# A change to a kernel

A Trainium2 kernel in raw Bass. Each change is traced through the code before it is run; then its result is given, and at the end why.

## The inputs

From the reference program:

~~~python
kernel_name = 'mk_cond_resid_d4_seqx_r4_d2e8c6'
~~~

The reference program's inputs, by name, type and shape:

~~~text
x: float32 [64, 64, 1024]
itok_B_0_15: int32 [64]
itok_B_0_2: int32 [64]
itok_B_0_7: int32 [64]
L0_cond_weights: float32 [16, 64, 64]
L1_cond_W: float32 [1024, 1024]
L1_cond_lora_A: float32 [5, 1024, 32]
L1_cond_lora_B_w: float32 [1024, 32]
L2_cond_weight: float32 [16, 1024, 1024]
L3_cond_W: float32 [1024, 1024]
L3_cond_Wr: float32 [8, 1024]
L3_cond_A: float32 [8, 16, 1024]
L3_cond_B: float32 [8, 1024, 16]
~~~

## The kernel

This version passes the check below. Parts that the changes do not touch are left out, as marked.

~~~python
from contextlib import ExitStack
import concourse.bass as bass
from concourse import mybir
ALU = mybir.AluOpType
ACT = mybir.ActivationFunctionType
F32 = mybir.dt.float32
F32R = mybir.dt.float32r
F16 = mybir.dt.float16
I32 = mybir.dt.int32
U32 = mybir.dt.uint32
X = mybir.AxisListType.X
ABSMAX = bass.bass_isa.ReduceOp.absmax
P = 128
EXPONENT = 0x7F800000
HI, LO = 0, 1
PASSES = [(HI, HI), (HI, LO), (LO, HI)]
TOP = 14
SCALE_MAX = 2.0 ** 60
WCHUNK = 2048
def cond_stack_kernel(nc, x, ids, W0, W1, A1, B1, W2, W3, A3, B3, shape_consts, out):
    B, C, D = x.shape
    NT = B * C // P
    K = D // P
    R1 = B1.shape[0]
    NL = A1.shape[2] // R1
    N1 = A1.shape[2]
    NE = A3.shape[2] - P
    N3 = A3.shape[2]
    RE = P // NE
    WN = K * D
    BANK = 512
    HALVES = D // BANK
    assert 2 * C == P and NT * 2 == B
    with ExitStack() as ctx:
        def sb(name, shape, dt):
            return ctx.enter_context(nc.sbuf_tensor(name, shape, dt))
        def ps(name, shape, dt):
            return ctx.enter_context(nc.psum_tensor(name, shape, dt))
        def sem(name):
            return ctx.enter_context(nc.semaphore(name))
        w1 = sb("w1", [P, 2, WN], F16)
        w3 = sb("w3", [P, 2, WN], F16)
        w2 = sb("w2", [P, 2 * 2 * WN], F16)
        raw = sb("raw", [P, WN], F32)
        a1 = sb("a1", [P, 2, K * N1], F16)
        a3 = sb("a3", [P, 2, K * N3], F16)
# ... lines 47 to 50 left out
        xin, x1, x2, x3 = (xs[:, i, :] for i in range(4))
        parts = sb("parts", [P, 2, D], F16)
        xT = [sb(f"x{n}T", [P, 2, K, P], F16) for n in (1, 2, 3)]
# ... lines 54 to 59 left out
        expo = sb("expo", [P, 3], F32)
# ... lines 61 to 63 left out
        inv3 = sb("inv3", [P, 1], F32)
        NW = 6
        W1_, A1_, W3_, A3_, SLOT = 0, 1, 2, 3, 4
        partmax = sb("partmax", [P, WN // WCHUNK], F32)
        wmax = sb("wmax", [P, 2], F32)
        wall = sb("wall", [P, 1], F32)
        onecol = sb("onecol", [P, 1], F32)
        wexpo = sb("wexpo", [P, 1], F32)
        wflip = sb("wflip", [P, 1], F32)
        wscale = sb("wscale", [P, NW], F32)
# ... lines 74 to 94 left out
        def in_parts(rows, cols, dt=F32):
            at, scratch_end[0] = scratch_end[0], scratch_end[0] + cols
            assert scratch_end[0] <= D
            return scratch[0:rows, at:at + cols].bitcast(dt)
# ... lines 99 to 105 left out
        before = in_parts(B, B)
# ... lines 107 to 112 left out
        VARIANT, N_1, N_2, R_1, R_2, AD_1, AD_2, SL_1, SL_2, NCTL = range(10)
        ctlf = raw[0:1, 0:NCTL * (NT + 1)].rearrange("p (n t) -> p n t", n=NCTL)
        ctl = sb("ctl", [1, NCTL, NT + 1], I32)
# ... lines 116 to 121 left out
        a1raw = xs[:, 1:4, :].rearrange("p a d -> p (a d)")[:, 0:K * N1]
        a3raw = xs[:, 1:4, :].rearrange("p a d -> p (a d)")[:, K * N1:K * (N1 + N3)]
        w1raw = w2[:, 2 * WN:4 * WN].bitcast(F32)
# ... lines 125 to 127 left out
        psZ = ps("psZ", [P, D], F32)
        psT = ps("psT", [P, 2, K, P], F16)
        psS = ps("psS", [P, BANK], F32)
        psU = ps("psU", [P, BANK], F32)
        ids_loaded = sem("ids_loaded")
        b1_loaded, b3_loaded = sem("b1_loaded"), sem("b3_loaded")
        a_loaded = [sem("a1_loaded"), sem("a3_loaded")]
        w1_loaded = [sem(f"w1_loaded{c}") for c in range(WN // WCHUNK)]
        raw_loaded = [sem(f"raw_loaded{c}") for c in range(WN // WCHUNK)]
# ... lines 137 to 144 left out
        wmax_ready = sem("wmax_ready")
        wall_ready = sem("wall_ready")
        wscale_ready = sem("wscale_ready")
        partmax_ready = sem("partmax_ready")
        fixed_hi, fixed_lo = sem("fixed_hi"), sem("fixed_lo")
        b_chain = sem("b_chain")
        b1_ready, b3_ready = sem("b1_ready"), sem("b3_ready")
        whi_ready = sem("whi_ready")
        wlo_ready = sem("wlo_ready")
        wprep_chain = sem("wprep_chain")
        tile_whi = sem("tile_whi")
        tile_wlo = sem("tile_wlo")
        l0_done, l1_done, l2_done, l3_done = (sem(f"l{n}_done") for n in range(4))
        la1_done, la3_done = sem("la1_done"), sem("la3_done")
        xT_done = [sem(f"x{n}T_done") for n in (1, 2, 3)]
        lowT_done, hgT_done = sem("lowT_done"), sem("hgT_done")
        x_ready = [sem(f"x{n}_ready") for n in (1, 2, 3)]
# ... lines 162 to 164 left out
        xT_copied = [sem(f"x{n}T_copied") for n in (1, 2, 3)]
# ... lines 166 to 172 left out
        low_chain = sem("low_chain")
        NCHUNK = WN // WCHUNK
        AT_A1, AT_A3, AT_W1 = 0, 1, 2
        def at_adapter(prior, later):
            return prior + (4 if later else 3)
        def at_w3(prior):
            return prior + 3
        def split_before(prior):
            return prior * NCHUNK + NCHUNK
        def raw_before(prior, later):
            return prior + 1 if later else prior
        SMALL_CHUNKS = 2
        block = ctx.enter_context(nc.Block())
        @block.sync
        def _(sp):
            def load_x(u, batch_of):
                if not (isinstance(u, int) and u == 0):
                    sp.wait_ge(x_ready[0], u)
                for h in range(2):
                    b = batch_of(h)
                    rows = slice(h * C, h * C + C)
                    sp.dma_start(xin[rows, :], x[bass.ds(b, 1)].rearrange("b c d -> (b c) d")
                                 ).then_inc(x_loaded, 16)
            def load_w0(u, adapter_of):
                for h in range(2):
                    rows = slice(h * C, h * C + C)
                    sp.dma_start(w0[rows, rows], W0[bass.ds(adapter_of(h), 1)].rearrange("a c d -> (a c) d")
                                 ).then_inc(w0_loaded, 16)
            def tile_loads(u):
                load_x(u, lambda h: sp.value_load(batch[0:1, bass.ds(2 * u + h, 1)], min_val=0, max_val=B - 1))
                load_w0(u, lambda h: sp.value_load(w0id[0:1, bass.ds(2 * u + h, 1)], min_val=0, max_val=W2.shape[0] - 1))
            def load_adapter(u, which, later=True):
                flag, r, ad = ((N_1, R_1, AD_1), (N_2, R_2, AD_2))[which]
                n = sp.value_load(ctl[0:1, flag, bass.ds(u, 1)], min_val=0, max_val=1)
                prior = sp.value_load(ctl[0:1, r, bass.ds(u, 1)], min_val=0, max_val=W2.shape[0] - 1)
                a = sp.value_load(ctl[0:1, ad, bass.ds(u, 1)], min_val=0, max_val=W2.shape[0] - 1)
                with sp.If(n > 0):
                    for c in range(NCHUNK):
                        cols = slice(c * WCHUNK, c * WCHUNK + WCHUNK)
                        if later or which:
                            sp.wait_ge(whi_ready, split_before(prior) - NCHUNK + c + 1)
                            sp.wait_ge(wlo_ready, split_before(prior) - NCHUNK + c + 1)
                        sp.dma_start(raw[:, cols], W2[bass.ds(a, 1)].rearrange("a p n -> (a p) n")[:, cols]
                                     ).then_inc(raw_loaded[c], 16)
            def load_w3():
                prior = sp.value_load(ctl[0:1, R_2, 0:1], min_val=0, max_val=1)
                for c in range(NCHUNK):
                    cols = slice(c * WCHUNK, c * WCHUNK + WCHUNK)
                    sp.wait_ge(whi_ready, split_before(prior) + c + 1)
                    sp.wait_ge(wlo_ready, split_before(prior) + c + 1)
                    sp.dma_start(raw[:, cols], W3[:, cols]).then_inc(raw_loaded[c], 16)
            def store(u):
                sp.wait_ge(out_ready, u + 1)
                for h in range(2):
                    b = sp.value_load(batch[0:1, bass.ds(2 * u + h, 1)], min_val=0, max_val=B - 1)
                    sp.dma_start(out[bass.ds(b, 1)].rearrange("b c d -> (b c) d"), x3[h * C:h * C + C, :]
                                 ).then_inc(stored, 16)
# ... lines 230 to 232 left out
            sp.dma_start(consts[:, :], shape_consts).then_inc(ids_loaded, 16)
            sp.dma_start(a1raw, A1.rearrange("p k n -> p (k n)")).then_inc(a_loaded[0], 16)
            sp.dma_start(a3raw, A3.rearrange("p k n -> p (k n)")).then_inc(a_loaded[1], 16)
            for c in range(NCHUNK):
                cols = slice(c * WCHUNK, c * WCHUNK + WCHUNK)
                sp.dma_start(w1raw[:, cols], W1[:, cols]).then_inc(w1_loaded[c], 16)
            sp.wait_ge(ctl_ready, 1)
            tile_loads(0)
            load_adapter(0, 0, later=False)
            for i in range(3):
                sp.dma_start(b1raw[i * R1:i * R1 + R1, :], B1).then_inc(b1_loaded, 16)
            sp.dma_start(b3raw, B3).then_inc(b3_loaded, 16)
            load_adapter(0, 1, later=False)
            tile_loads(1)
            load_w3()
            sp.wait_ge(fixed_hi, SMALL_CHUNKS + NCHUNK)
            sp.wait_ge(fixed_lo, SMALL_CHUNKS + NCHUNK)
            load_adapter(1, 0)
            load_adapter(1, 1)
            with sp.Fori(1, NT - 1) as t:
                tile_loads(t + 1)
                load_adapter(t + 1, 0)
                store(t - 1)
                load_adapter(t + 1, 1)
            store(NT - 2)
            store(NT - 1)
            sp.wait_ge(stored, 32 * NT)
# ... lines 260 to 268 left out
            def new_adapters(u, later):
                for which in range(2):
                    flag, r = ((N_1, R_1), (N_2, R_2))[which]
                    n = pool.value_load(ctl[0:1, flag, bass.ds(u, 1)], min_val=0, max_val=1)
                    prior = pool.value_load(ctl[0:1, r, bass.ds(u, 1)], min_val=0, max_val=NT)
                    with pool.If(n > 0):
                        over_partitions(at_adapter(prior, later))
# ... lines 276 to 284 left out
        def _(act):
            def high_parts(chunks, src, dst, n, scale_ap, done):
                for c in chunks:
                    at, m = c * WCHUNK, min(n, c * WCHUNK + WCHUNK)
                    nc.scalar.activation(dst(at, m), src[:, at:m], ACT.Copy, scale=scale_ap).then_inc(done, 1)
            def new_adapter(u, which, chunks, later):
                flag, r, sl = ((N_1, R_1, SL_1), (N_2, R_2, SL_2))[which]
                n = act.value_load(ctl[0:1, flag, bass.ds(u, 1)], min_val=0, max_val=1)
                prior = act.value_load(ctl[0:1, r, bass.ds(u, 1)], min_val=0, max_val=NT)
                slot = act.value_load(ctl[0:1, sl, bass.ds(u, 1)], min_val=0, max_val=1)
                with act.If(n > 0):
                    act.wait_ge(wscale_ready, at_adapter(prior, later) + 1)
                    high_parts(chunks, raw, lambda c, m: w2[:, bass.ds(slot * (2 * WN) + c, m - c)], WN,
                               wscale[:, bass.ds(slot + SLOT, 1)], whi_ready)
            def high_part(n, u):
                act.wait_ge(scale_ready[n], u + 1)
                nc.scalar.activation(parts[:, HI, :], (x1, x2, x3)[n], ACT.Copy, scale=scale[:, n:n + 1]
                                     ).then_inc(hi_ready[n], 1)
            def copy_transposed(n, u):
                act.wait_ge(xT_done[n], u + 1)
                nc.scalar.copy(xT[n][:, HI], psT[:, HI])
                nc.scalar.copy(xT[n][:, LO], psT[:, LO]).then_inc(xT_copied[n], 1)
            def copy_lowT(u):
                act.wait_ge(lowT_done, u + 1)
                nc.scalar.copy(lowT[:, :], psU[0:3 * R1, 0:P]).then_inc(lowT_copied, 1)
            def copy_hgT(u):
                act.wait_ge(hgT_done, u + 1)
                nc.scalar.copy(hgT[:, :, :], psU[:, 0:2 * P].rearrange("p (a n) -> p a n", a=2)).then_inc(hgT_copied, 1)
            def gate_exp(u):
                act.wait_ge(top_ready, u + 1)
                nc.scalar.activation(g[:, 0:1], top8[:, 1:2], ACT.Exp, bias=nmax[:, 0:1]).then_inc(exp_ready, 1)
            def tile_step(t, first, last):
                if not first:
                    copy_transposed(2, t - 1)
                    new_adapter(t, 0, [2], True)
                copy_lowT(t)
                if not first:
                    new_adapter(t, 0, [3], True)
                    new_adapter(t, 1, range(NCHUNK), True)
                else:
                    new_adapter(0, 0, range(NCHUNK), False)
                    new_adapter(0, 1, range(NCHUNK), False)
                act.drain().then_inc(tile_whi, 1)
                act.wait_ge(*((xT_done[0], 1) if first else (xT_done[2], t)))
                high_part(1, t)
                if not first:
                    gate_exp(t - 1)
                copy_transposed(1, t)
                if not last:
                    high_part(0, t + 1)
                if not first:
                    copy_hgT(t - 1)
                if not last:
                    copy_transposed(0, t + 1)
                if first:
                    act.wait_ge(wscale_ready, at_w3(act.value_load(ctl[0:1, R_2, 0:1], min_val=0, max_val=1) + 1) + 1)
                    high_parts(range(NCHUNK), raw, lambda c, m: w3[:, HI, c:m], WN, wscale[:, W3_:W3_ + 1], fixed_hi)
                high_part(2, t)
                if not last:
                    new_adapter(t + 1, 0, [0, 1], True)
            act.wait_ge(wscale_ready, AT_A1 + 1)
            high_parts([0], a1raw, lambda c, m: a1[:, HI, c:m], K * N1, wscale[:, A1_:A1_ + 1], fixed_hi)
            act.wait_ge(wscale_ready, AT_A3 + 1)
            high_parts([0], a3raw, lambda c, m: a3[:, HI, c:m], K * N3, wscale[:, A3_:A3_ + 1], fixed_hi)
            act.wait_ge(wscale_ready, AT_W1 + 1)
            high_parts(range(NCHUNK), w1raw, lambda c, m: w1[:, HI, c:m], WN, wscale[:, W1_:W1_ + 1], whi_ready)
            act.wait_ge(ctl_ready, 1)
            high_part(0, 0)
            copy_transposed(0, 0)
            tile_step(0, True, False)
            with act.Fori(1, NT - 1) as t:
                tile_step(t, False, False)
# ... lines 357 to 361 left out
        def _(dve):
            def scale_from(maxima, e, f, chain, base):
                nc.vector.tensor_scalar(f.bitcast(I32), maxima.bitcast(I32), EXPONENT, EXPONENT,
                                        ALU.bitwise_and, ALU.bitwise_xor).then_inc(chain, 1)
                nc.vector.tensor_scalar(e.bitcast(I32), maxima.bitcast(I32), EXPONENT, None,
                                        ALU.bitwise_and).then_inc(chain, 1)
                dve.wait_ge(chain, base + 2)
            WLINKS = 4
            def weight_scale(i, col, src, n, loaded):
                for c, (semaphore, value) in enumerate(loaded):
                    at, m = c * WCHUNK, min(n, c * WCHUNK + WCHUNK)
                    dve.wait_ge(semaphore, value)
                    last = nc.vector.tensor_reduce(partmax[:, c:c + 1], src[:, at:m], X, ALU.max,
                                                   apply_absolute_value=True)
                last.then_inc(partmax_ready, 1)
                dve.wait_ge(partmax_ready, i + 1)
                nc.vector.tensor_reduce(wmax[:, 0:1], partmax[:, 0:len(loaded)], X, ALU.max).then_inc(wmax_ready, 1)
                dve.wait_ge(wall_ready, i + 1)
                base = i * WLINKS
                scale_from(wall[:, 0:1], wexpo[:, :], wflip[:, :], wprep_chain, base)
                at = bass.ds(col, 1)
                nc.vector.tensor_scalar(winv[:, at], wexpo[:, :], 2.0 ** TOP / SCALE_MAX, 2.0 ** -TOP,
                                        ALU.max, ALU.mult).then_inc(wprep_chain, 1)
                nc.vector.tensor_scalar(winvtop[:, at], wexpo[:, :], 2.0 ** TOP / SCALE_MAX, 2.0 ** (-2 * TOP),
                                        ALU.max, ALU.mult).then_inc(wprep_chain, 1)
                nc.vector.tensor_scalar(wscale[:, at], wflip[:, :], 2.0 ** (TOP - 1), SCALE_MAX,
                                        ALU.mult, ALU.min).then_inc(wscale_ready, 1)
            def low_parts(i, src, hi, lo, n, scale_ap, hi_done, hi_base, lo_done):
                dve.wait_ge(wprep_chain, i * WLINKS + WLINKS)
                dve.wait_ge(wscale_ready, i + 1)
                for j, c in enumerate(range(0, n, WCHUNK)):
                    m = min(n, c + WCHUNK)
                    dve.wait_ge(hi_done, hi_base + j + 1)
                    nc.vector.scalar_tensor_tensor(out=lo(c, m), in0=src[:, c:m], scalar=scale_ap, in1=hi(c, m),
                                                   op0=ALU.mult, op1=ALU.subtract).then_inc(lo_done, 1)
            def raw_chunks(before):
                return [(semaphore, before * 16 + 16) for semaphore in raw_loaded]
            def adapter_event(u, which, body, later=True):
                flag, r, sl = ((N_1, R_1, SL_1), (N_2, R_2, SL_2))[which]
                n = dve.value_load(ctl[0:1, flag, bass.ds(u, 1)], min_val=0, max_val=1)
                prior = dve.value_load(ctl[0:1, r, bass.ds(u, 1)], min_val=0, max_val=NT)
                slot = dve.value_load(ctl[0:1, sl, bass.ds(u, 1)], min_val=0, max_val=1)
                with dve.If(n > 0):
                    body(prior, slot, later)
            def adapter_scale(prior, slot, later):
                weight_scale(at_adapter(prior, later), slot + SLOT, raw, WN, raw_chunks(raw_before(prior, later)))
            def adapter_low(prior, slot, later):
                low_parts(at_adapter(prior, later), raw, lambda c, m: w2[:, bass.ds(slot * (2 * WN) + c, m - c)],
                          lambda c, m: w2[:, bass.ds(slot * (2 * WN) + (WN + c), m - c)], WN,
                          wscale[:, bass.ds(slot + SLOT, 1)], whi_ready, split_before(prior), wlo_ready)
            def adapter_both(prior, slot, later):
                adapter_scale(prior, slot, later)
                adapter_low(prior, slot, later)
            def new_adapters(u, later=True):
                adapter_event(u, 0, adapter_low, later)
                adapter_event(u, 1, adapter_both, later)
                dve.drain().then_inc(tile_wlo, 1)
            ROWLINKS = (4, 6, 5)
            def split_rows(n, u):
                src = (x1, x2, x3)[n]
                base = u * ROWLINKS[n]
                dve.wait_ge(x_ready[n], u + 1)
                nc.vector.tensor_reduce(rowmax[:, n:n + 1], src, X, ALU.max, apply_absolute_value=True
                                        ).then_inc(scale_chain[n], 1)
                dve.wait_ge(scale_chain[n], base + 1)
                e, f = expo[:, n:n + 1], flip[:, n:n + 1]
                scale_from(rowmax[:, n:n + 1], e, f, scale_chain[n], base + 1)
                nc.vector.tensor_scalar(scale[:, n:n + 1], f, 2.0 ** (TOP - 1), SCALE_MAX,
                                        ALU.mult, ALU.min).then_inc(scale_ready[n], 1)
                if n == 1:
                    nc.vector.tensor_tensor(w2inv[:, 0:1], winvtop[:, SLOT:SLOT + 1], notslot[:, bass.ds(u, 1)],
                                            ALU.mult).then_inc(scale_chain[n], 1)
                    dve.wait_ge(scale_chain[n], base + 4)
                    nc.vector.scalar_tensor_tensor(out=w2inv[:, 1:2], in0=winvtop[:, SLOT + 1:SLOT + 2],
                                                   scalar=tok[:, 2, bass.ds(u, 1)], in1=w2inv[:, 0:1],
                                                   op0=ALU.mult, op1=ALU.add).then_inc(scale_chain[n], 1)
                    dve.wait_ge(scale_chain[n], base + 5)
                by = (winvtop[:, W1_:W1_ + 1], w2inv[:, 1:2], winvtop[:, W3_:W3_ + 1])[n]
                nc.vector.tensor_scalar(unscale[:, n:n + 1], e, 2.0 ** TOP / SCALE_MAX, by,
                                        ALU.max, ALU.mult).then_inc(scale_chain[n], 1)
                if n == 2:
                    nc.vector.tensor_scalar(inv3[:, :], e, 2.0 ** TOP / SCALE_MAX, winvtop[:, A3_:A3_ + 1],
                                            ALU.max, ALU.mult).then_inc(scale_chain[n], 1)
                dve.wait_ge(hi_ready[n], u + 1)
                dve.wait_ge(scale_ready[n], u + 1)
                dve.wait_ge(scale_chain[n], base + ROWLINKS[n])
                nc.vector.scalar_tensor_tensor(out=parts[:, LO, :], in0=src, scalar=scale[:, n:n + 1],
                                               in1=parts[:, HI, :], op0=ALU.mult, op1=ALU.subtract
                                               ).then_inc(lo_ready[n], 1)
            def make_x1(u):
                dve.wait_ge(l0_done, u + 1)
                nc.vector.tensor_tensor(x1, psZ[:, :], xin, ALU.add).then_inc(x_ready[0], 1)
                split_rows(0, u)
            def make_x2(u):
                dve.wait_ge(l1_done, u + 1)
                nc.vector.scalar_tensor_tensor(out=x2, in0=psY[:, :], scalar=unscale[:, 0:1], in1=x1,
                                               op0=ALU.mult, op1=ALU.add).then_inc(x_ready[1], 1)
                split_rows(1, u)
            def make_x3(u, first):
                dve.wait_ge(l2_done, u + 1)
                if not first:
                    dve.wait_ge(stored, u * 32)
                nc.vector.scalar_tensor_tensor(out=x3, in0=psZ[:, :], scalar=unscale[:, 1:2], in1=x2,
                                               op0=ALU.mult, op1=ALU.add).then_inc(x_ready[2], 1)
                split_rows(2, u)
            def make_out(u):
                dve.wait_ge(l3_done, u + 1)
                nc.vector.scalar_tensor_tensor(out=x3, in0=psY[:, :], scalar=unscale[:, 2:3], in1=x3,
                                               op0=ALU.mult, op1=ALU.add).then_inc(out_ready, 1)
            def make_low(u):
                dve.wait_ge(la1_done, u + 1)
                nc.vector.scalar_tensor_tensor(
                    out=lowm[:, :, :], in0=psS[:, 0:N1].rearrange("p (l r) -> p r l", l=NL), scalar=c1[:, 0:1],
                    in1=lmask[:, bass.ds(u, 1), :].to_broadcast([P, R1, NL]),
                    op0=ALU.mult, op1=ALU.mult).then_inc(low_masked, 1)
                dve.wait_ge(low_masked, u + 1)
                nc.vector.tensor_reduce(low[:, :], lowm[:, :, :], X, ALU.add).then_inc(low_chain, 1)
                dve.wait_ge(low_chain, u * 2 + 1)
                nc.vector.tensor_copy(lowp[:, 2, :], low[:, :])
                nc.vector.tensor_copy(lowp[:, 0, :], low[:, :]).then_inc(low_chain, 1)
                dve.wait_ge(low_chain, u * 2 + 2)
                nc.vector.tensor_tensor(lowp[:, 1, :], low[:, :], lowp[:, 0, :].bitcast(F32), ALU.subtract
                                        ).then_inc(low_ready, 1)
            GLINKS = 11
            def make_gates(u):
                base = u * GLINKS
                nc.vector.tensor_scalar(lbias[:, :], iotae, tok[:, 1, bass.ds(u, 1)], 5.0, ALU.is_equal, ALU.mult
                                        ).then_inc(gate_chain, 1)
                dve.wait_ge(gate_chain, base + 1)
                dve.wait_ge(la3_done, u + 1)
                nc.vector.scalar_tensor_tensor(out=logits[:, :], in0=psS[:, P:N3], scalar=inv3[:, 0:1],
                                               in1=lbias[:, :],
                                               op0=ALU.mult, op1=ALU.add).then_inc(gate_chain, 1)
                dve.drain()
                nc.vector.max(top8[:, :], logits[:, :]).then_inc(gate_chain, 1)
                dve.wait_ge(gate_chain, base + 3)
                nc.vector.tensor_scalar(nmax[:, :], top8[:, 0:1], -1.0, None, ALU.mult).then_inc(top_ready, 1)
                nc.vector.max_index(topi[:, :], top8[:, :], logits[:, :]).then_inc(gate_chain, 1)
                dve.wait_ge(gate_chain, base + 4)
                nc.vector.tensor_copy(topf[:, :], topi[:, :]).then_inc(gate_chain, 1)
                dve.wait_ge(exp_ready, u + 1)
                nc.vector.tensor_scalar(g[:, 1:2], g[:, 0:1], 1.0, None, ALU.add).then_inc(gate_chain, 1)
                dve.wait_ge(gate_chain, base + 6)
                nc.vector.reciprocal(g[:, 2:3], g[:, 1:2]).then_inc(gate_chain, 1)
                dve.wait_ge(gate_chain, base + 7)
                nc.vector.tensor_scalar(g[:, 3:4], g[:, 2:3], g[:, 0:1], c3[:, 0:1], ALU.mult, ALU.mult
                                        ).then_inc(gate_chain, 1)
                nc.vector.tensor_scalar(gates[:, 0, :], iotae, topf[:, 0:1], g[:, 2:3], ALU.is_equal, ALU.mult
                                        ).then_inc(gate_chain, 1)
                dve.wait_ge(gate_chain, base + 9)
                nc.vector.tensor_scalar(gates[:, 1, :], iotae, topf[:, 1:2], g[:, 3:4], ALU.is_equal, ALU.mult
                                        ).then_inc(gate_chain, 1)
                dve.wait_ge(gate_chain, base + 10)
                nc.vector.scalar_tensor_tensor(out=gates[:, 0, :], in0=gates[:, 0, :], scalar=c3[:, 0:1],
                                               in1=gates[:, 1, :], op0=ALU.mult, op1=ALU.add
                                               ).then_inc(gate_chain, 1)
                dve.wait_ge(gate_chain, base + 11)
                nc.vector.tensor_tensor(hg[:, :].rearrange("p (e r) -> p e r", e=NE),
                                        psS[:, 0:P].rearrange("p (e r) -> p e r", e=NE),
                                        gates[:, 0, :].unsqueeze(2).to_broadcast([P, NE, RE]),
                                        ALU.mult).then_inc(hg_chain, 1)
                dve.wait_ge(hg_chain, u * 2 + 1)
                nc.vector.tensor_copy(hgp[:, HI, :], hg[:, :]).then_inc(hg_chain, 1)
                dve.wait_ge(hg_chain, u * 2 + 2)
                nc.vector.tensor_tensor(hgp[:, LO, :], hg[:, :], hgp[:, HI, :].bitcast(F32), ALU.subtract
                                        ).then_inc(hg_ready, 1)
            def tile_step(t, first, last):
                make_x2(t)
                if not first:
                    make_gates(t - 1)
                if not last:
                    make_x1(t + 1)
                if first:
                    prepare_w3()
                if not last:
                    adapter_event(t + 1, 0, adapter_scale)
                if not first:
                    make_out(t - 1)
                make_x3(t, first)
                if not last:
                    make_low(t + 1)
                    new_adapters(t + 1)
            links = [0]
            def link(ins):
                ins.then_inc(route_chain, 1)
                links[0] += 1
                dve.wait_ge(route_chain, links[0])
# ... lines 549 to 576 left out
            def pair(row, h):
                return row.rearrange("p (t h) -> p h t", h=2)[:, h, :]
            def ctl_row(n):
                return ctlf[:, n, 0:NT]
# ... lines 581 to 599 left out
            for n in range(NL):
                nc.vector.tensor_scalar(lmask[:, :, n], tok[:, 0, :], float(n), 0.5, ALU.is_equal, ALU.mult)
            link(nc.vector.memset(lbias[:, :], 0.0))
            def prepare(i, src, n, dst, col, loaded, hi_done, before, lo_done):
                weight_scale(i, col, src, n, loaded)
                low_parts(i, src, lambda c, m: dst[:, HI, c:m], lambda c, m: dst[:, LO, c:m], n,
                          wscale[:, col:col + 1], hi_done, before, lo_done)
            def prepare_w3():
                prior = dve.value_load(ctl[0:1, R_2, 0:1], min_val=0, max_val=1) + 1
                prepare(at_w3(prior), raw, WN, w3, W3_, raw_chunks(prior), fixed_hi, SMALL_CHUNKS, fixed_lo)
                link(nc.vector.tensor_scalar(c3[:, :], wscale[:, W3_:W3_ + 1], winv[:, A3_:A3_ + 1], 2.0,
                                             ALU.mult, ALU.mult))
            def prepare_b1():
                dve.wait_ge(b1_loaded, 16 * 3)
                link(nc.vector.tensor_copy(b1[:, :], b1raw))
                low_rows = slice(2 * R1, 3 * R1)
                nc.vector.tensor_tensor(b1[low_rows, :], b1raw[low_rows, :], b1[low_rows, :].bitcast(F32),
                                        ALU.subtract).then_inc(b1_ready, 1)
            def prepare_b3():
                dve.wait_ge(b3_loaded, 16)
                link(nc.vector.tensor_copy(b3[:, HI, :], b3raw))
                nc.vector.tensor_tensor(b3[:, LO, :], b3raw, b3[:, HI, :].bitcast(F32),
                                        ALU.subtract).then_inc(b3_ready, 1)
            prepare(AT_A1, a1raw, K * N1, a1, A1_, [(a_loaded[0], 16)], fixed_hi, 0, fixed_lo)
            prepare(AT_A3, a3raw, K * N3, a3, A3_, [(a_loaded[1], 16)], fixed_hi, 1, fixed_lo)
            prepare(AT_W1, w1raw, WN, w1, W1_, [(semaphore, 16) for semaphore in w1_loaded], whi_ready, 0, wlo_ready)
            link(nc.vector.tensor_tensor(c1[:, :], wscale[:, W1_:W1_ + 1], winv[:, A1_:A1_ + 1], ALU.mult))
            dve.wait_ge(fixed_lo, SMALL_CHUNKS)
            dve.wait_ge(wlo_ready, NCHUNK)
            make_x1(0)
            prepare_b1()
            adapter_event(0, 0, adapter_scale, False)
            make_low(0)
            new_adapters(0, False)
            prepare_b3()
            tile_step(0, True, False)
            with dve.Fori(1, NT - 1) as t:
# ... lines 637 to 641 left out
        def _(pe):
# ... lines 643 to 677 left out
            BEFORE, AFTER = range(K - 2), range(K - 2, K)
# ... lines 679 to 730 left out
                def weights(slot, part, k):
                    at = (slot * 2 + part) * WN + k * D + n * BANK
                    return w2[:, at:at + BANK]
# ... lines 734 to 793 left out
def kernel(**inputs):
# ... lines 795 to 801 left out
    def by_contraction(w):
        return _np.ascontiguousarray(w.reshape(w.shape[0], k, 128).transpose(2, 1, 0))
    def flat(w):
        return w.reshape(128, -1)
# ... lines 806 to 809 left out
    a1 = _np.ascontiguousarray(inputs["L1_cond_lora_A"].reshape(nl, k, 128, r1).transpose(2, 1, 0, 3)).reshape(128, k, nl * r1)
    a3 = by_contraction(_np.concatenate([inputs["L3_cond_A"].reshape(ne * r3, d), inputs["L3_cond_Wr"]], 0))
# ... lines 812 to 831 left out
    ap = {n: nc.dram_tensor(f"in_{n}", a.shape, _mybir.dt.from_np(a.dtype), kind="ExternalInput").ap()
          for n, a in arrays.items()}
    out = nc.dram_tensor("out", x.shape, _mybir.dt.float32, kind="ExternalOutput").ap()
# ... lines 835 to 839 left out
~~~

## The check

Each version is built for the chip and then run in the instruction-level simulator with its race detector on. The run must end, and the outputs must be finite and agree with the reference within bounds. A version can fail by a data race, a semaphore race, a deadlock, NaN or inf, wrong values, a read of memory that it has not written, or a refusal by the build. The simulator fills memory that was never written with NaN and refuses most reads of bytes that still belong to an earlier tile. The race detector takes semaphore waits and drains, with what follows from them, as order. Queue order serves between TensorE's matmuls and transposes, except in the row-tile case below; on another engine it does not order a compute instruction's write after an earlier compute instruction's read, whatever the distance. It also counts as data races, when nothing orders them, two engines on one PSUM bank and 32-partition quadrant, reads included; two matmuls from different row tiles of one tiling mode into one bank and quadrant; and two Pool instructions in which different Q7 cores both read or both write the same 16 partitions, the cores being counted from each operand's start partition. A wait on an engine's compute instruction covers its earlier compute instructions. Most reads of SBUF or PSUM bytes last written under another tensor's name are refused, padding included.

## Change 1, to the kernel above

~~~diff
--- before.py
+++ after.py
@@ -6,6 +6,7 @@
 F32 = mybir.dt.float32
 F32R = mybir.dt.float32r
 F16 = mybir.dt.float16
+BF16 = mybir.dt.bfloat16
 I32 = mybir.dt.int32
 U32 = mybir.dt.uint32
 X = mybir.AxisListType.X
@@ -64,7 +65,8 @@
         inv3 = sb("inv3", [P, 1], F32)
         NW = 6
         W1_, A1_, W3_, A3_, SLOT = 0, 1, 2, 3, 4
-        partmax = sb("partmax", [P, WN // WCHUNK], F32)
+        BOUND = 1024
+        partmax = sb("partmax", [P, WN // BOUND], F32)
         wmax = sb("wmax", [P, 2], F32)
         wall = sb("wall", [P, 1], F32)
         onecol = sb("onecol", [P, 1], F32)
@@ -129,6 +131,8 @@
         psT = ps("psT", [P, 2, K, P], F16)
         psS = ps("psS", [P, BANK], F32)
         psU = ps("psU", [P, BANK], F32)
+        over_x1T, over_x2T = (xT[n][:, :, :, :].rearrange("p a k n -> p (a k n)").bitcast(BF16) for n in (0, 1))
+        over_psT = psT[:, :, :, :].rearrange("p a k n -> p (a k n)").bitcast(F32)
         ids_loaded = sem("ids_loaded")
         b1_loaded, b3_loaded = sem("b1_loaded"), sem("b3_loaded")
         a_loaded = [sem("a1_loaded"), sem("a3_loaded")]
@@ -173,6 +177,7 @@
         low_chain = sem("low_chain")
         NCHUNK = WN // WCHUNK
         AT_A1, AT_A3, AT_W1 = 0, 1, 2
+        UNITS = WN // BOUND
         def at_adapter(prior, later):
             return prior + (4 if later else 3)
         def at_w3(prior):
@@ -181,6 +186,8 @@
             return prior * NCHUNK + NCHUNK
         def raw_before(prior, later):
             return prior + 1 if later else prior
+        def raw_chunks(before):
+            return [(semaphore, before * 16 + 16) for semaphore in raw_loaded]
         SMALL_CHUNKS = 2
         block = ctx.enter_context(nc.Block())
         @block.sync
@@ -201,7 +208,7 @@
             def tile_loads(u):
                 load_x(u, lambda h: sp.value_load(batch[0:1, bass.ds(2 * u + h, 1)], min_val=0, max_val=B - 1))
                 load_w0(u, lambda h: sp.value_load(w0id[0:1, bass.ds(2 * u + h, 1)], min_val=0, max_val=W2.shape[0] - 1))
-            def load_adapter(u, which, later=True):
+            def load_adapter(u, which, later=True, after_w3=False):
                 flag, r, ad = ((N_1, R_1, AD_1), (N_2, R_2, AD_2))[which]
                 n = sp.value_load(ctl[0:1, flag, bass.ds(u, 1)], min_val=0, max_val=1)
                 prior = sp.value_load(ctl[0:1, r, bass.ds(u, 1)], min_val=0, max_val=W2.shape[0] - 1)
@@ -209,7 +216,10 @@
                 with sp.If(n > 0):
                     for c in range(NCHUNK):
                         cols = slice(c * WCHUNK, c * WCHUNK + WCHUNK)
-                        if later or which:
+                        if after_w3:
+                            sp.wait_ge(fixed_hi, SMALL_CHUNKS + c + 1)
+                            sp.wait_ge(fixed_lo, SMALL_CHUNKS + c + 1)
+                        elif later or which:
                             sp.wait_ge(whi_ready, split_before(prior) - NCHUNK + c + 1)
                             sp.wait_ge(wlo_ready, split_before(prior) - NCHUNK + c + 1)
                         sp.dma_start(raw[:, cols], W2[bass.ds(a, 1)].rearrange("a p n -> (a p) n")[:, cols]
@@ -233,27 +243,28 @@
             sp.dma_start(consts[:, :], shape_consts).then_inc(ids_loaded, 16)
             sp.dma_start(a1raw, A1.rearrange("p k n -> p (k n)")).then_inc(a_loaded[0], 16)
             sp.dma_start(a3raw, A3.rearrange("p k n -> p (k n)")).then_inc(a_loaded[1], 16)
-            for c in range(NCHUNK):
+            def load_w1(c):
                 cols = slice(c * WCHUNK, c * WCHUNK + WCHUNK)
                 sp.dma_start(w1raw[:, cols], W1[:, cols]).then_inc(w1_loaded[c], 16)
+            load_w1(0)
             sp.wait_ge(ctl_ready, 1)
             tile_loads(0)
+            for c in range(1, NCHUNK):
+                load_w1(c)
             load_adapter(0, 0, later=False)
             for i in range(3):
                 sp.dma_start(b1raw[i * R1:i * R1 + R1, :], B1).then_inc(b1_loaded, 16)
             sp.dma_start(b3raw, B3).then_inc(b3_loaded, 16)
+            tile_loads(1)
             load_adapter(0, 1, later=False)
-            tile_loads(1)
             load_w3()
-            sp.wait_ge(fixed_hi, SMALL_CHUNKS + NCHUNK)
-            sp.wait_ge(fixed_lo, SMALL_CHUNKS + NCHUNK)
-            load_adapter(1, 0)
-            load_adapter(1, 1)
+            load_adapter(1, 0, after_w3=True)
             with sp.Fori(1, NT - 1) as t:
                 tile_loads(t + 1)
+                load_adapter(t, 1)
                 load_adapter(t + 1, 0)
                 store(t - 1)
-                load_adapter(t + 1, 1)
+            load_adapter(NT - 1, 1)
             store(NT - 2)
             store(NT - 1)
             sp.wait_ge(stored, 32 * NT)
@@ -287,12 +298,34 @@
                 for c in chunks:
                     at, m = c * WCHUNK, min(n, c * WCHUNK + WCHUNK)
                     nc.scalar.activation(dst(at, m), src[:, at:m], ACT.Copy, scale=scale_ap).then_inc(done, 1)
-            def new_adapter(u, which, chunks, later):
+            def bound(i, src, n, loaded, over, piece):
+                units, per_piece = UNITS * i, piece // BOUND
+                for at in range(0, n, piece):
+                    if at:
+                        act.wait_ge(partmax_ready, units + at // BOUND)
+                    elif not (isinstance(i, int) and i == 0):
+                        act.wait_ge(wscale_ready, i)
+                    if at % WCHUNK == 0:
+                        act.wait_ge(*loaded[at // WCHUNK])
+                    m = min(n, at + piece)
+                    nc.scalar.activation(over[:, 0:m - at], src[:, at:m], ACT.Abs,
+                                         accum_out=partmax[:, at // piece:at // piece + 1]
+                                         ).then_inc(partmax_ready, per_piece if n > piece else UNITS)
+                act.drain()
+            def bound_adapter(u, which, over, piece, later):
+                flag, r = ((N_1, R_1), (N_2, R_2))[which]
+                n = act.value_load(ctl[0:1, flag, bass.ds(u, 1)], min_val=0, max_val=1)
+                prior = act.value_load(ctl[0:1, r, bass.ds(u, 1)], min_val=0, max_val=NT)
+                with act.If(n > 0):
+                    bound(at_adapter(prior, later), raw, WN, raw_chunks(raw_before(prior, later)), over, piece)
+            def new_adapter(u, which, chunks, later, used_by=None):
                 flag, r, sl = ((N_1, R_1, SL_1), (N_2, R_2, SL_2))[which]
                 n = act.value_load(ctl[0:1, flag, bass.ds(u, 1)], min_val=0, max_val=1)
                 prior = act.value_load(ctl[0:1, r, bass.ds(u, 1)], min_val=0, max_val=NT)
                 slot = act.value_load(ctl[0:1, sl, bass.ds(u, 1)], min_val=0, max_val=1)
                 with act.If(n > 0):
+                    if used_by is not None:
+                        act.wait_ge(l2_done, used_by + 1)
                     act.wait_ge(wscale_ready, at_adapter(prior, later) + 1)
                     high_parts(chunks, raw, lambda c, m: w2[:, bass.ds(slot * (2 * WN) + c, m - c)], WN,
                                wscale[:, bass.ds(slot + SLOT, 1)], whi_ready)
@@ -314,43 +347,60 @@
                 act.wait_ge(top_ready, u + 1)
                 nc.scalar.activation(g[:, 0:1], top8[:, 1:2], ACT.Exp, bias=nmax[:, 0:1]).then_inc(exp_ready, 1)
             def tile_step(t, first, last):
-                if not first:
+                if first:
+                    copy_lowT(0)
+                    new_adapter(0, 0, range(NCHUNK), False)
+                    act.wait_ge(xT_done[0], 1)
+                else:
                     copy_transposed(2, t - 1)
-                    new_adapter(t, 0, [2], True)
-                copy_lowT(t)
-                if not first:
                     new_adapter(t, 0, [3], True)
-                    new_adapter(t, 1, range(NCHUNK), True)
-                else:
-                    new_adapter(0, 0, range(NCHUNK), False)
-                    new_adapter(0, 1, range(NCHUNK), False)
-                act.drain().then_inc(tile_whi, 1)
-                act.wait_ge(*((xT_done[0], 1) if first else (xT_done[2], t)))
+                    copy_lowT(t)
                 high_part(1, t)
                 if not first:
                     gate_exp(t - 1)
                 copy_transposed(1, t)
+                bound_adapter(t, 1, over_x1T, 2 * BOUND, not first)
+                new_adapter(t, 1, range(NCHUNK), not first)
+                act.drain().then_inc(tile_whi, 1)
                 if not last:
                     high_part(0, t + 1)
                 if not first:
                     copy_hgT(t - 1)
-                if not last:
+                if first:
+                    third = at_w3(act.value_load(ctl[0:1, R_2, 0:1], min_val=0, max_val=1) + 1)
+                    bound(third, raw, WN, raw_chunks(third - 3), over_x1T, 2 * BOUND)
+                    copy_transposed(0, 1)
+                    high_w3(third, [0, 1])
+                    high_part(2, 0)
+                    high_w3(third, [2, 3])
+                    bound_adapter(1, 0, over_x2T, 2 * BOUND, True)
+                    new_adapter(1, 0, [0, 1, 2], True)
+                elif not last:
+                    bound_adapter(t + 1, 0, over_x1T, 2 * BOUND, True)
                     copy_transposed(0, t + 1)
-                if first:
-                    act.wait_ge(wscale_ready, at_w3(act.value_load(ctl[0:1, R_2, 0:1], min_val=0, max_val=1) + 1) + 1)
-                    high_parts(range(NCHUNK), raw, lambda c, m: w3[:, HI, c:m], WN, wscale[:, W3_:W3_ + 1], fixed_hi)
-                high_part(2, t)
-                if not last:
-                    new_adapter(t + 1, 0, [0, 1], True)
+                    new_adapter(t + 1, 0, [0], True, used_by=t)
+                    high_part(2, t)
+                    new_adapter(t + 1, 0, [1, 2], True)
+                else:
+                    high_part(2, t)
+            def high_w3(i, chunks):
+                act.wait_ge(wscale_ready, i + 1)
+                high_parts(chunks, raw, lambda c, m: w3[:, HI, c:m], WN, wscale[:, W3_:W3_ + 1], fixed_hi)
+            bound(AT_A1, a1raw, K * N1, [(a_loaded[0], 16)], over_x1T, 2 * BOUND)
+            bound(AT_A3, a3raw, K * N3, [(a_loaded[1], 16)], over_x1T, 2 * BOUND)
             act.wait_ge(wscale_ready, AT_A1 + 1)
             high_parts([0], a1raw, lambda c, m: a1[:, HI, c:m], K * N1, wscale[:, A1_:A1_ + 1], fixed_hi)
             act.wait_ge(wscale_ready, AT_A3 + 1)
             high_parts([0], a3raw, lambda c, m: a3[:, HI, c:m], K * N3, wscale[:, A3_:A3_ + 1], fixed_hi)
+            bound(AT_W1, w1raw, WN, [(semaphore, 16) for semaphore in w1_loaded], over_x1T, 2 * BOUND)
+            high_part(0, 0)
             act.wait_ge(wscale_ready, AT_W1 + 1)
-            high_parts(range(NCHUNK), w1raw, lambda c, m: w1[:, HI, c:m], WN, wscale[:, W1_:W1_ + 1], whi_ready)
+            high_parts([0, 1], w1raw, lambda c, m: w1[:, HI, c:m], WN, wscale[:, W1_:W1_ + 1], whi_ready)
+            copy_transposed(0, 0)
+            high_parts([2, 3], w1raw, lambda c, m: w1[:, HI, c:m], WN, wscale[:, W1_:W1_ + 1], whi_ready)
             act.wait_ge(ctl_ready, 1)
-            high_part(0, 0)
-            copy_transposed(0, 0)
+            act.wait_ge(xT_copied[0], 1)
+            bound_adapter(0, 0, over_psT, BOUND, False)
             tile_step(0, True, False)
             with act.Fori(1, NT - 1) as t:
                 tile_step(t, False, False)
@@ -367,15 +417,9 @@
                                         ALU.bitwise_and).then_inc(chain, 1)
                 dve.wait_ge(chain, base + 2)
             WLINKS = 4
-            def weight_scale(i, col, src, n, loaded):
-                for c, (semaphore, value) in enumerate(loaded):
-                    at, m = c * WCHUNK, min(n, c * WCHUNK + WCHUNK)
-                    dve.wait_ge(semaphore, value)
-                    last = nc.vector.tensor_reduce(partmax[:, c:c + 1], src[:, at:m], X, ALU.max,
-                                                   apply_absolute_value=True)
-                last.then_inc(partmax_ready, 1)
-                dve.wait_ge(partmax_ready, i + 1)
-                nc.vector.tensor_reduce(wmax[:, 0:1], partmax[:, 0:len(loaded)], X, ALU.max).then_inc(wmax_ready, 1)
+            def weight_scale(i, col, pieces):
+                dve.wait_ge(partmax_ready, i * UNITS + UNITS)
+                nc.vector.tensor_reduce(wmax[:, 0:1], partmax[:, 0:pieces], X, ALU.max).then_inc(wmax_ready, 1)
                 dve.wait_ge(wall_ready, i + 1)
                 base = i * WLINKS
                 scale_from(wall[:, 0:1], wexpo[:, :], wflip[:, :], wprep_chain, base)
@@ -386,38 +430,43 @@
                                         ALU.max, ALU.mult).then_inc(wprep_chain, 1)
                 nc.vector.tensor_scalar(wscale[:, at], wflip[:, :], 2.0 ** (TOP - 1), SCALE_MAX,
                                         ALU.mult, ALU.min).then_inc(wscale_ready, 1)
-            def low_parts(i, src, hi, lo, n, scale_ap, hi_done, hi_base, lo_done):
+            def low_parts(i, src, hi, lo, n, scale_ap, hi_done, hi_base, lo_done, chunks):
                 dve.wait_ge(wprep_chain, i * WLINKS + WLINKS)
                 dve.wait_ge(wscale_ready, i + 1)
-                for j, c in enumerate(range(0, n, WCHUNK)):
-                    m = min(n, c + WCHUNK)
+                for j in chunks:
+                    c, m = j * WCHUNK, min(n, j * WCHUNK + WCHUNK)
                     dve.wait_ge(hi_done, hi_base + j + 1)
                     nc.vector.scalar_tensor_tensor(out=lo(c, m), in0=src[:, c:m], scalar=scale_ap, in1=hi(c, m),
                                                    op0=ALU.mult, op1=ALU.subtract).then_inc(lo_done, 1)
-            def raw_chunks(before):
-                return [(semaphore, before * 16 + 16) for semaphore in raw_loaded]
-            def adapter_event(u, which, body, later=True):
+            def adapter_event(u, which, later, body):
                 flag, r, sl = ((N_1, R_1, SL_1), (N_2, R_2, SL_2))[which]
                 n = dve.value_load(ctl[0:1, flag, bass.ds(u, 1)], min_val=0, max_val=1)
                 prior = dve.value_load(ctl[0:1, r, bass.ds(u, 1)], min_val=0, max_val=NT)
                 slot = dve.value_load(ctl[0:1, sl, bass.ds(u, 1)], min_val=0, max_val=1)
                 with dve.If(n > 0):
                     body(prior, slot, later)
-            def adapter_scale(prior, slot, later):
-                weight_scale(at_adapter(prior, later), slot + SLOT, raw, WN, raw_chunks(raw_before(prior, later)))
-            def adapter_low(prior, slot, later):
+            def first_scale(prior, slot, later):
+                weight_scale(at_adapter(prior, later), slot + SLOT, WN // (2 * BOUND if later else BOUND))
+            def adapter_low(prior, slot, later, chunks):
                 low_parts(at_adapter(prior, later), raw, lambda c, m: w2[:, bass.ds(slot * (2 * WN) + c, m - c)],
                           lambda c, m: w2[:, bass.ds(slot * (2 * WN) + (WN + c), m - c)], WN,
-                          wscale[:, bass.ds(slot + SLOT, 1)], whi_ready, split_before(prior), wlo_ready)
-            def adapter_both(prior, slot, later):
-                adapter_scale(prior, slot, later)
-                adapter_low(prior, slot, later)
-            def new_adapters(u, later=True):
-                adapter_event(u, 0, adapter_low, later)
-                adapter_event(u, 1, adapter_both, later)
+                          wscale[:, bass.ds(slot + SLOT, 1)], whi_ready, split_before(prior), wlo_ready, chunks)
+            def first_low(prior, slot, later):
+                adapter_low(prior, slot, later, range(NCHUNK - 1))
+            def first_low_end(prior, slot, later):
+                adapter_low(prior, slot, later, [NCHUNK - 1])
+            def second(prior, slot, later):
+                weight_scale(at_adapter(prior, later), slot + SLOT, WN // (2 * BOUND))
+                adapter_low(prior, slot, later, range(NCHUNK))
+            def finish_adapters(u, later):
+                adapter_event(u, 0, later, first_low_end)
+                adapter_event(u, 1, later, second)
                 dve.drain().then_inc(tile_wlo, 1)
             ROWLINKS = (4, 6, 5)
             def split_rows(n, u):
+                split_scale(n, u)
+                split_low(n, u)
+            def split_scale(n, u):
                 src = (x1, x2, x3)[n]
                 base = u * ROWLINKS[n]
                 dve.wait_ge(x_ready[n], u + 1)
@@ -436,6 +485,10 @@
                                                    scalar=tok[:, 2, bass.ds(u, 1)], in1=w2inv[:, 0:1],
                                                    op0=ALU.mult, op1=ALU.add).then_inc(scale_chain[n], 1)
                     dve.wait_ge(scale_chain[n], base + 5)
+            def split_low(n, u):
+                src = (x1, x2, x3)[n]
+                base = u * ROWLINKS[n]
+                e = expo[:, n:n + 1]
                 by = (winvtop[:, W1_:W1_ + 1], w2inv[:, 1:2], winvtop[:, W3_:W3_ + 1])[n]
                 nc.vector.tensor_scalar(unscale[:, n:n + 1], e, 2.0 ** TOP / SCALE_MAX, by,
                                         ALU.max, ALU.mult).then_inc(scale_chain[n], 1)
@@ -529,18 +582,23 @@
                 make_x2(t)
                 if not first:
                     make_gates(t - 1)
+                finish_adapters(t, not first)
                 if not last:
                     make_x1(t + 1)
                 if first:
                     prepare_w3()
+                    make_x3(0, True)
+                    make_low(1)
+                    adapter_event(1, 0, True, first_scale)
+                    adapter_event(1, 0, True, first_low)
+                    return
+                make_out(t - 1)
                 if not last:
-                    adapter_event(t + 1, 0, adapter_scale)
-                if not first:
-                    make_out(t - 1)
-                make_x3(t, first)
+                    adapter_event(t + 1, 0, True, first_scale)
+                make_x3(t, False)
                 if not last:
                     make_low(t + 1)
-                    new_adapters(t + 1)
+                    adapter_event(t + 1, 0, True, first_low)
             links = [0]
             def link(ins):
                 ins.then_inc(route_chain, 1)
@@ -600,13 +658,13 @@
             for n in range(NL):
                 nc.vector.tensor_scalar(lmask[:, :, n], tok[:, 0, :], float(n), 0.5, ALU.is_equal, ALU.mult)
             link(nc.vector.memset(lbias[:, :], 0.0))
-            def prepare(i, src, n, dst, col, loaded, hi_done, before, lo_done):
-                weight_scale(i, col, src, n, loaded)
+            def fixed_low(i, src, n, dst, col, hi_done, before, lo_done):
                 low_parts(i, src, lambda c, m: dst[:, HI, c:m], lambda c, m: dst[:, LO, c:m], n,
-                          wscale[:, col:col + 1], hi_done, before, lo_done)
+                          wscale[:, col:col + 1], hi_done, before, lo_done, range(-(-n // WCHUNK)))
             def prepare_w3():
                 prior = dve.value_load(ctl[0:1, R_2, 0:1], min_val=0, max_val=1) + 1
-                prepare(at_w3(prior), raw, WN, w3, W3_, raw_chunks(prior), fixed_hi, SMALL_CHUNKS, fixed_lo)
+                weight_scale(at_w3(prior), W3_, WN // (2 * BOUND))
+                fixed_low(at_w3(prior), raw, WN, w3, W3_, fixed_hi, SMALL_CHUNKS, fixed_lo)
                 link(nc.vector.tensor_scalar(c3[:, :], wscale[:, W3_:W3_ + 1], winv[:, A3_:A3_ + 1], 2.0,
                                              ALU.mult, ALU.mult))
             def prepare_b1():
@@ -620,17 +678,24 @@
                 link(nc.vector.tensor_copy(b3[:, HI, :], b3raw))
                 nc.vector.tensor_tensor(b3[:, LO, :], b3raw, b3[:, HI, :].bitcast(F32),
                                         ALU.subtract).then_inc(b3_ready, 1)
-            prepare(AT_A1, a1raw, K * N1, a1, A1_, [(a_loaded[0], 16)], fixed_hi, 0, fixed_lo)
-            prepare(AT_A3, a3raw, K * N3, a3, A3_, [(a_loaded[1], 16)], fixed_hi, 1, fixed_lo)
-            prepare(AT_W1, w1raw, WN, w1, W1_, [(semaphore, 16) for semaphore in w1_loaded], whi_ready, 0, wlo_ready)
+            weight_scale(AT_A1, A1_, 1)
+            fixed_low(AT_A1, a1raw, K * N1, a1, A1_, fixed_hi, 0, fixed_lo)
+            weight_scale(AT_A3, A3_, 1)
+            fixed_low(AT_A3, a3raw, K * N3, a3, A3_, fixed_hi, 1, fixed_lo)
+            dve.wait_ge(fixed_lo, SMALL_CHUNKS)
+            dve.wait_ge(l0_done, 1)
+            nc.vector.tensor_tensor(x1, psZ[:, :], xin, ALU.add).then_inc(x_ready[0], 1)
+            split_scale(0, 0)
+            weight_scale(AT_W1, W1_, WN // (2 * BOUND))
+            dve.wait_ge(wprep_chain, AT_W1 * WLINKS + WLINKS)
+            split_low(0, 0)
+            fixed_low(AT_W1, w1raw, WN, w1, W1_, whi_ready, 0, wlo_ready)
             link(nc.vector.tensor_tensor(c1[:, :], wscale[:, W1_:W1_ + 1], winv[:, A1_:A1_ + 1], ALU.mult))
-            dve.wait_ge(fixed_lo, SMALL_CHUNKS)
             dve.wait_ge(wlo_ready, NCHUNK)
-            make_x1(0)
             prepare_b1()
-            adapter_event(0, 0, adapter_scale, False)
             make_low(0)
-            new_adapters(0, False)
+            adapter_event(0, 0, False, first_scale)
+            adapter_event(0, 0, False, first_low)
             prepare_b3()
             tile_step(0, True, False)
             with dve.Fori(1, NT - 1) as t:
~~~

### Trace

1. The diff, in order.
- Adds BF16. `partmax` grows to WN/BOUND columns. `over_x1T`, `over_x2T` and `over_psT` are views of `xT[0]`, `xT[1]` and `psT`.
- Adds `UNITS`; moves `raw_chunks` outward.
- SP: `after_w3` waits, W1 loads split around `ctl_ready`, both unconditional `fixed_*` waits removed, `load_adapter(t, 1)` moved into trip t.
- ACT: maxima replaced by Abs activations with `accum_out`; new order of splits, copies and `tile_whi`; `l2_done` wait.
- DVE: reductions removed; `first_scale`, `first_low`, `first_low_end`, `second`; `finish_adapters(t)` placed after `make_x2(t)`; startup reordered.

2. Sizes. `psZ` is P x D fp32, `HALVES = D // BANK`, and `psT` has K*512 bytes per partition. With D = 1024, K = 8, WN = 8192, NCHUNK = 4 and UNITS = 8, which fits the 16 KiB of PSUM. `over_x1T` has 2048 bf16 elements, equal to 2*BOUND; `over_psT` has 1024 fp32, equal to BOUND. ScalarE writing 4-byte elements to PSUM is legal by the Trainium skill's PSUM page. The views keep their tensors' names.

3. Does the piece count match? For W1, i = 2, units = 16, increments of 2, waits 18, 20, 22; DVE waits 24. For adapter (0,0), i = 3, units = 24, eight increments of 1, and DVE reduces 8 columns. A1 and A3 take one increment of 8 and one column. Each count closes. `wait_ge(wscale_ready, i)` orders a new `partmax` write after DVE's last read.

4. Is a sum an acceptable bound? The sum of absolutes is at least the maximum, so fp16 does not overflow. For ordinary weights it costs some bits of headroom, while hi and lo still keep enough. The scale remains a power of two.

5. Are the dump buffers free? `bound_adapter(t, 1, over_x1T)` follows `copy_transposed(1, t)`, whose wait on `xT_done[1]` covers earlier TensorE reads of `xT[0]`, since x2 needed `l1_done`. Writing `over_x2T` in tile 0 follows `high_part(2, 0)`, which waits on a scale made after `l2_done` 1. `bound` ends in `act.drain()`, so `copy_transposed(0, t+1)` is ordered. `over_psT` follows `copy_transposed(0, 0)` with an explicit wait, and a later `hi_ready[1]` precedes the x2 transposes' use of parts.

6. Startup. x1 overlaps `a1raw`; DVE waits `fixed_lo` 2 and the lows waited `fixed_hi`, so those readers have finished. `split_low(0,0)` reads `winvtop` of W1 after `wprep_chain` 12. ACT's `high_part(0,0)` needs only `scale_ready[0]`, made before `weight_scale(AT_W1)`. No printed cycle appears. The TensorE waits are left out.

7. Raw buffer and the removed waits. `load_w3()` is followed by `load_adapter(1, 0, after_w3=True)`, whose `fixed_*` waits sit inside `with sp.If(n > 0)`. What if N_1[1] = 0? In trip 1 `tile_loads(2)` waits `x_ready[0]` 2, which comes from `make_x1(1)`, traced before `prepare_w3`. Then `load_adapter(2, 0)` waits only `whi_ready`/`wlo_ready` for the earlier adapter, counts met before W3 is consumed. The DMA into `raw` would then be unordered against the W3 split. From `store(0)` on, `out_ready` 1 covers it. So this is a race for inputs in which (1,0) brings no new adapter and (2,0) does. The routing values are in omitted lines.

8. Adapter scale against its readers. `split_scale` for n = 1 computes `w2inv[:, 0:1]` from `winvtop[:, SLOT:SLOT + 1]` and adds `winvtop[:, SLOT + 1:SLOT + 2]` times `tok[:, 2, u]`. Before the change, `new_adapters(t)` ran `adapter_both` before `make_x2(t)`, so both columns were those of tile t. Now `tile_step` traces `make_x2(t)`, which runs `split_rows(1, t)`, then `make_gates(t - 1)`, then `finish_adapters(t, ...)`. The last runs `second`, whose `weight_scale` writes `winvtop[:, slot + SLOT]`.

9. Hand run, tile 0 with N_2[0] = 1 and the second adapter in slot 1. `first_scale` fills SLOT; `make_x2(0)` reads SLOT+1 before event (0,1) has written it; then `second` writes it. `unscale[:, 1:2]` is already made from the old column, and `make_x3(0)` multiplies psZ, which used the new weights, by it. Does anything recompute `w2inv`? `split_low` only reads `w2inv[:, 1:2]`; `make_x3` reads `unscale`. Nothing repairs it.

10. Middle trip t with N_2[t] = 1: the column belongs to the slot's former adapter. If both sum bounds have one exponent, the power-of-two value is equal and harmless; otherwise the rows are off by a factor of two or more. The first fill of slot 1 has no former adapter, so a second-event first fill uses whatever was initially there. An initialisation is not printed; without one this is a read of memory that it has not written, with one a finite wrong factor.

11. Same-engine overwrite of `winvtop` after the `w2inv` read: `dve.wait_ge(scale_chain[n], base + 5)` covers both reads, so this inversion is no race, just an older value.

12. Slot reuse: `used_by=t` waits `l2_done` t+1 before hi chunk 0, and lows follow hi. `new_adapter(t, 1)` precedes `tile_whi`, and `second` precedes `tile_wlo`. Those waits protect the weights but not the dequantising factor.

13. Weighing. The stale factor hits any tile whose second event first fills a slot or changes exponent. The raw race needs a narrower placement of new adapters near tiles 1 and 2. Both depend on the drawn routing, which is not printed, so a pass remains possible. The likelier fault is the wrong factor on x3, forecast as finite wrong values if `winvtop` is initialised in the omitted lines.

Verdict before the run: it gives wrong values (chance of passing: 36 in 100).

### Result

The version deadlocked.

~~~text
DeadlockException: Deadlock detected!
simulate(): machine quiescent with 12 timeline(s) still parked — deadlock:
  Core 0: DVE waits for ACT, ACT waits for DVE.
  The program has branches, so an instruction said to be still to come may never run.
  Core 0: DVE is stuck at I-2627 (TensorScalarPtr, kernel.py:439): fixed_hi (Sem125) is 4 and must be >= 5. ACT I-1341 (Activation, kernel.py:300) would add 1, but comes 1 instruction after I-1339, where ACT is stuck; 1 more instruction would add to it.
  Core 0: ACT is stuck at I-1339 (Activation, kernel.py:334): scale3_ready (Sem151) is 0 and must be >= 1. DVE I-2640 (TensorScalarPtr, kernel.py:478) would add 1, but comes 8 instructions after I-2627, where DVE is stuck; 2 more instructions would add to it.
  Core 0: PL is stuck at I-946 (TensorTensor, kernel.py:275): wmax_ready (Sem121) is 5 and must be 
~~~

## Trying a fix

DVE I-2627 needs `fixed_hi` 5 and sees 4: two small chunks plus W3 chunks 0 and 1. Chunk 2 is in `high_w3(third, [2, 3])`, placed by the change behind `high_part(2, 0)`, where ACT needs `scale3_ready` 1. `make_x3(0, True)` gives that only after `prepare_w3()` consumed all four chunks. The last line is cut. A repair must supply all W3 high parts first; swapping two ACT lines keeps DVE's order.

Two order slips of the change sit behind this. By step 8, `w2inv` reads `winvtop` before `second` writes it; `load_w3` counts a second adapter in tile 0, so this would show. The factor belongs after `finish_adapters`. By step 7, W3's protection is conditional on `n`; waits after that load make it unconditional.

~~~diff
--- before.py
+++ after.py
@@ -260,4 +260,6 @@
             load_w3()
             load_adapter(1, 0, after_w3=True)
+            sp.wait_ge(fixed_hi, SMALL_CHUNKS + NCHUNK)
+            sp.wait_ge(fixed_lo, SMALL_CHUNKS + NCHUNK)
             with sp.Fori(1, NT - 1) as t:
                 tile_loads(t + 1)
@@ -372,6 +374,6 @@
                     copy_transposed(0, 1)
                     high_w3(third, [0, 1])
+                    high_w3(third, [2, 3])
                     high_part(2, 0)
-                    high_w3(third, [2, 3])
                     bound_adapter(1, 0, over_x2T, 2 * BOUND, True)
                     new_adapter(1, 0, [0, 1, 2], True)
@@ -478,19 +480,24 @@
                 nc.vector.tensor_scalar(scale[:, n:n + 1], f, 2.0 ** (TOP - 1), SCALE_MAX,
                                         ALU.mult, ALU.min).then_inc(scale_ready[n], 1)
-                if n == 1:
-                    nc.vector.tensor_tensor(w2inv[:, 0:1], winvtop[:, SLOT:SLOT + 1], notslot[:, bass.ds(u, 1)],
-                                            ALU.mult).then_inc(scale_chain[n], 1)
-                    dve.wait_ge(scale_chain[n], base + 4)
-                    nc.vector.scalar_tensor_tensor(out=w2inv[:, 1:2], in0=winvtop[:, SLOT + 1:SLOT + 2],
-                                                   scalar=tok[:, 2, bass.ds(u, 1)], in1=w2inv[:, 0:1],
-                                                   op0=ALU.mult, op1=ALU.add).then_inc(scale_chain[n], 1)
-                    dve.wait_ge(scale_chain[n], base + 5)
+            def unscale_rows(n, by):
+                nc.vector.tensor_scalar(unscale[:, n:n + 1], expo[:, n:n + 1], 2.0 ** TOP / SCALE_MAX, by,
+                                        ALU.max, ALU.mult).then_inc(scale_chain[n], 1)
+            def unscale_x2(u):
+                base = u * ROWLINKS[1]
+                nc.vector.tensor_tensor(w2inv[:, 0:1], winvtop[:, SLOT:SLOT + 1], notslot[:, bass.ds(u, 1)],
+                                        ALU.mult).then_inc(scale_chain[1], 1)
+                dve.wait_ge(scale_chain[1], base + 4)
+                nc.vector.scalar_tensor_tensor(out=w2inv[:, 1:2], in0=winvtop[:, SLOT + 1:SLOT + 2],
+                                               scalar=tok[:, 2, bass.ds(u, 1)], in1=w2inv[:, 0:1],
+                                               op0=ALU.mult, op1=ALU.add).then_inc(scale_chain[1], 1)
+                dve.wait_ge(scale_chain[1], base + 5)
+                unscale_rows(1, w2inv[:, 1:2])
+                dve.wait_ge(scale_chain[1], base + ROWLINKS[1])
             def split_low(n, u):
                 src = (x1, x2, x3)[n]
                 base = u * ROWLINKS[n]
                 e = expo[:, n:n + 1]
-                by = (winvtop[:, W1_:W1_ + 1], w2inv[:, 1:2], winvtop[:, W3_:W3_ + 1])[n]
-                nc.vector.tensor_scalar(unscale[:, n:n + 1], e, 2.0 ** TOP / SCALE_MAX, by,
-                                        ALU.max, ALU.mult).then_inc(scale_chain[n], 1)
+                if n != 1:
+                    unscale_rows(n, winvtop[:, W1_:W1_ + 1] if n == 0 else winvtop[:, W3_:W3_ + 1])
                 if n == 2:
                     nc.vector.tensor_scalar(inv3[:, :], e, 2.0 ** TOP / SCALE_MAX, winvtop[:, A3_:A3_ + 1],
@@ -498,5 +505,5 @@
                 dve.wait_ge(hi_ready[n], u + 1)
                 dve.wait_ge(scale_ready[n], u + 1)
-                dve.wait_ge(scale_chain[n], base + ROWLINKS[n])
+                dve.wait_ge(scale_chain[n], base + (3 if n == 1 else ROWLINKS[n]))
                 nc.vector.scalar_tensor_tensor(out=parts[:, LO, :], in0=src, scalar=scale[:, n:n + 1],
                                                in1=parts[:, HI, :], op0=ALU.mult, op1=ALU.subtract
@@ -584,4 +591,5 @@
                     make_gates(t - 1)
                 finish_adapters(t, not first)
+                unscale_x2(t)
                 if not last:
                     make_x1(t + 1)
~~~

ACT now brings `fixed_hi` to 6 before it waits for the x3 scale, so DVE can reach `make_x3`. The x2 chain still has six links per tile: three in `split_scale`, three after `finish_adapters`, whose drain orders the factor behind `winvtop`. The SP waits count only what `prepare_w3` produces. The left-out TensorE order is the main risk, above all whether `la1_done` 2 comes before the x3 copy, then races over the dump views in later tiles. Chance of passing: 70 in 100.

The patched version passed the check.

The run confirms that the cycle is gone, but the patched version was not run on a chip. The patch cures it: on ACT, chunks 2 and 3 again come before the x3 split, as all W3 chunks did before the change. "must supply" is too strong: DVE could run `make_x3` between its W3 lows. "counts a second adapter" does not hold here: `load_w3` counts `R_2[0]` plus one adapters, and `wmax_ready` 5 leaves one. "this would show" loses that ground. "only what `prepare_w3` produces" is false: ACT raises `fixed_hi`. The factor and SP hunks are unproven.

## Why change 1 failed

DVE waits for the high part of W3 chunk 2, which stands behind ACT's wait for the x3 scale. That scale stands behind DVE's wait, so neither engine can move. The rule comes from the code's waits and in-order queues. Before the change, ACT split all the W3 chunks before `high_part(2, t)`. The Trainium skill's debugging page lists unsatisfiable semaphore waits as a cause of hangs, and its TensorE page calls ACT and DVE strict FIFO, so a chip would hang too.

The trace in hindsight. No step compared the two first-tile sequences around W3. Step 5 used the wait in `high_part(2, 0)` only to free `over_x2T`, never asking what DVE must finish first. Step 6 wrote "No printed cycle appears" for startup alone.

Steps 8 to 10 found `second` writing `winvtop` after `make_x2(t)` has read it. The patched version makes the factor after `finish_adapters`. The message's `wmax_ready` of 5 means A1, A3, W1, W3 and one adapter. `at_w3(R_2[0] + 1)` then gives `R_2[0]` as 0. That one adapter came by the first event of tile 0.

Step 7's conditional race on `raw` is closed by the two SP waits. Step 13 took the factor for the likelier fault, but the run stopped before any output could show it.

To carry over. When a change reorders work on engines that wait for each other, write their sequences side by side. For each wait, check that the increment it needs does not stand behind a wait of the partner that can be met only after this one.
